# A change to a kernel

A Trainium2 kernel in raw Bass. Each change is traced through the code before it is run; then its result is given, and at the end why.

## The inputs

From the reference program:

~~~python
kernel_name = 'mk_vit_tower_d1_tok_img768_r4_592249'
~~~

The reference program's inputs, by name, type and shape:

~~~text
x: float32 [8, 3, 64, 64]
L0_tok_W0: float32 [64, 48]
L0_tok_b0: float32 [64]
L0_tok_W1: float32 [64, 192]
L0_tok_b1: float32 [64]
L0_tok_W2: float32 [64, 768]
L0_tok_b2: float32 [64]
L0_tok_Wf: float32 [192, 192]
L0_tok_bf: float32 [192]
L0_tok_idx0: int32 [4096]
L0_tok_idx1: int32 [1024]
L0_tok_idx2: int32 [256]
L0_attn_W_qkv: float32 [192, 576]
L0_attn_W_out: float32 [192, 192]
L0_attn_b_out: float32 [192]
L0_ffn_norm_scale: float32 [192]
L0_ffn_gate_w: float32 [16, 192]
L0_ffn_gate_b: float32 [16]
L0_ffn_mlp1_w: float32 [16, 768, 192]
L0_ffn_mlp1_b: float32 [16, 768]
L0_ffn_mlp2_w: float32 [16, 192, 384]
L0_ffn_mlp2_b: float32 [16, 192]
~~~

## The kernel

This version passes the check below. Parts that the changes do not touch are left out, as marked.

~~~python
import numpy as np
import concourse.bass as bass
from concourse import mybir
from contextlib import ExitStack
F32 = mybir.dt.float32
F16 = mybir.dt.float16
I32 = mybir.dt.int32
U32 = mybir.dt.uint32
ALU = mybir.AluOpType
ACT = mybir.ActivationFunctionType
AX = mybir.AxisListType
P = 128
NB, NTOK, D = 8, 256, 192
NT = NB * NTOK // P
ROWS = NB * NTOK
D1 = D - P
EMB, GP, CH = 64, 16, 3
HD = 16
NH, NH0 = D // HD, P // HD
HW = HD + 1
ND0 = NH0 * HW
NDW = NH * HW
QW = 2 * P
NE, TOPK, HID = 16, 4, 384
QT = ROWS // P
TILES = ROWS * TOPK // P + NE - 1
STEPS = TILES
RING = 8
ROWC = D1 + 5
CAP = ROWS + P
HC = HID // P
ROWW = D + NE + 1
BUFS = 4
S1 = 2.0 ** 9
S2 = 2.0 ** 9
SA = 2.0 ** 9
SQ = 2.0 ** 9
LN_EPS, RMS_EPS, ATT_EPS = 1e-5, 1e-5, 1e-6
LIMIT, ALPHA = 7.0, 1.702
SIGMAX = float(1.0 / (1.0 + np.exp(-np.float64(LIMIT * ALPHA))))
MAGIC = 1597463007.0
def build(nc, x0, x1, x2, idx, w0t, w1t, w2t, wft, bcol, wqk, wo, gw, gb, m1a, m1c, m2, sraw,
          c32, c16, p1, p2, pads, out):
    with ExitStack() as ctx:
        def sb(name, shape, dt=F32):
            return ctx.enter_context(nc.sbuf_tensor(name, shape, dt))
        def sem(name):
            return ctx.enter_context(nc.semaphore(name))
        xs = nc.dram_tensor("xs", [NE * CAP + P, ROWW], F32, kind="Internal").ap()
        acc_odd = nc.dram_tensor("acc_odd", [ROWS + P, D], F32, kind="Internal").ap()
        W1s = sb("W1s", [P, NE, 4, 2 * HID], F16)
        W2s = sb("W2s", [P, NE, 2, HC * D], F16)
        C32 = sb("C32", [P, 128 + ND0 + 16 + 2 + NE])
        C16 = sb("C16", [P, 128 * 3 + ND0 + 2 * NE + P], F16)
        srow_raw = sb("srow_raw", [P, 4])
        srow = sb("srow", [P, 3])
        ident, bmask = C32[:, 0:128], C32[:, 128:128 + ND0]
        c0 = 128 + ND0
        iota16, pcol, offcol, capb = (C32[:, c0:c0 + NE], C32[:, c0 + 16:c0 + 17], C32[:, c0 + 17:c0 + 18],
                                      C32[:, c0 + 18:c0 + 18 + NE])
        ident16, ustrict, ones16 = C16[:, 0:128], C16[:, 128:256], C16[:, 256:384]
        den16 = C16[:, 384:384 + ND0]
        base16 = C16[:, 384 + ND0:384 + ND0 + 2 * NE]
        bcol16 = C16[0:ROWC, 384 + ND0 + 2 * NE:384 + ND0 + 2 * NE + P]
        idx_sb = sb("idx_sb", [P, 42 + NT], I32)
        WF0 = sb("WF0", [P, D])
        WF1 = sb("WF1", [D1 + 1, D])
        BC = sb("BC", [P, 2])
        WA = sb("WA", [P, 2 * (QW + 2 * D) + 2 * D])
        WQK = WA[:, 0:2 * (QW + 2 * D)].rearrange("p (k n) -> p k n", k=2)
        WO = WA[:, 2 * (QW + 2 * D):2 * (QW + 2 * D) + 2 * D].rearrange("p (k n) -> p k n", k=2)
        WQK16 = sb("WQK16", [P, 4, QW + 2 * D], F16)
        GW = sb("GW", [P, 2, NE])
        GS = sb("GS", [P, 2, NE])
        GS16 = sb("GS16", [P, 4, NE], F16)
        GB = sb("GB", [P, NE])
        lz = sb("lz", [P, D])
        h_all = sb("h_all", [P, NT, D])
        RW = 11136
        R = sb("R", [P, RW])
        mark = [0]
        def carve(shape, dt=F32, parts=P):
            n = 1
            for k in shape:
                n *= k
            words = n if dt != F16 else n // 2
            a = mark[0]
            mark[0] += words
            assert mark[0] <= RW, mark[0]
            v = R[0:parts, a:a + words]
            if dt != F32:
                v = v.bitcast(dt)
            if len(shape) == 1:
                return v
            names = "abcde"[:len(shape)]
            return v.rearrange("p (" + " ".join(names) + ") -> p " + " ".join(names),
                               **{names[k]: shape[k] for k in range(len(shape))})
        G = 2 * HID
# ... lines 99 to 112 left out
        o2 = carve([64])
        W0T = carve([64], parts=48)
        W1T = carve([2, 64], parts=96)
        W2T = carve([8, 64], parts=96)
        P1 = carve([256])
        P2 = carve([512])
        mark[0] = RW - 2 * ROWS
        assert mark[0] >= x2w + 1024 + 256 + 64 + 64 + 128 + 512 + 256 + 512
        CT0 = carve([ROWS])
        CT1 = carve([ROWS], parts=D1 + 1)
        B2r = CT0[:, 0:768].rearrange("p (b n) -> p b n", b=8)
        B1r = CT0[:, 768:1536].rearrange("p (b n) -> p b n", b=8)
        B0r = G2w.rearrange("p (k b n) -> p k b n", k=2, b=8)
        CT0v = CT0.rearrange("p (b k t) -> p b k t", b=8, k=2)
        def raw(e):
            if e < NE - 2:
                return W1r[:, e + 2, 0:G], W1r[0:ROWC, e + 2, G:2 * G], W2r[:, e + 2, :]
            if e == NE - 2:
                a = 2 * 2 * D
                return hw[:, a + 192:a + 192 + G], hw[0:ROWC, a + 192 + G:a + 192 + 2 * G], hw[:, a + 192 + 2 * G:a + 192 + 2 * G + HC * D]
            return G1w, raw_c15, raw_d15
# ... lines 134 to 138 left out
        nw2 = carve([2, 3, 4])
        hn, hr = carve([2, D]), carve([2, 2, 2 * D], F16)
        tail = mark[0]
        hnT = carve([2, 3, 256], F16)
        ek, rk, phk = carve([2, D]), carve([2, D]), carve([2, 2, D])
        vx = carve([2, 2, NDW])
        eq, rq, phq = carve([2 * 256]), carve([2 * 256]), carve([2, 256])
        kvm = carve([NDW])
        assert mark[0] <= RW - 2 * ROWS
        rowb = carve([BUFS, 2, ROWW])
        rows = rowb.rearrange("p s t n -> p (s t n)").bitcast(F16).rearrange("p (s t n) -> p s t n", s=BUFS, t=2)
        att, zz = carve([2, D]), carve([2, 2 * NH])
        attT = carve([2, 256])
        tp = carve([2, D])
        g_all = carve([NT, NE])
        tpT = WA[:, 0:768].bitcast(F16).rearrange("p (s c n) -> p s c n", s=2, c=3)
        oh = WA[:, 1024:1280].rearrange("p (s t k e) -> p s t k e", s=2, t=2, k=TOPK)
        mx8, ix8 = carve([2, 8]), carve([2, 8], U32)
        ixf, ew, es = carve([2, TOPK]), carve([2, 2, TOPK]), carve([2])
        ohw = carve([2, TOPK, NE])
        Mx, Mall = carve([NT, NE], F16), carve([NB, NE], F16)
        sl_i = carve([BUFS, 8], I32)
        mark[0] = tail
        cnt_i, cnt, tt_e = carve([NE], I32), carve([6, NE]), carve([6])
        mark[0] = 4 * D
        Ct, Cb = carve([2, 3, P], F16), carve([2, P], F16, parts=67)
        sg, lin, uu, av = (carve([2, HID]) for _ in range(4))
        ah, al = carve([2, HID], F16), carve([2, HID], F16)
        yv = carve([4, D])
        tab = sb("tab", [1, 2, P], I32)
        prow = sb("prow", [1, NE], I32)
        Grw = carve([RING * ROWW])
        Gr = Grw.bitcast(F16).rearrange("p (s n) -> p s n", s=RING)
        Gr32 = Grw.rearrange("p (s n) -> p s n", s=RING)
        pairs = [ctx.enter_context(nc.psum_tensor(f"pair{k}", [P, 2, 512], F32)) for k in range(4)]
        bank = [pairs[(k + 1) // 2 % 4][:, (k + 1) % 2, :] for k in range(8)]
        kvb = pairs[1]
        hntb = bank[0][:, 0:384].bitcast(F16)
        tptb = bank[7][:, 0:384].bitcast(F16)
        l1pair = [pairs[3], pairs[2]]
        l0bank = [bank[2], bank[7]]
        trs = [bank[0][:, 0:256].bitcast(F16), bank[7][:, 0:256].bitcast(F16)]
        s_c = sem("s_consts_loaded"); s_idx = sem("s_idx_loaded"); s_lw = sem("s_level_weights_loaded")
        s_aw = sem("s_attention_weights_loaded")
        s_raw = [sem(f"s_expert_loaded{e}") for e in range(NE)]
        s_dup = sem("s_high_tails_doubled")
        s_sr = sem("s_scales_ready"); s_hi = sem("s_high_parts"); s_lo = sem("s_low_parts");
        s_g2 = sem("s_level2_gathered"); s_g1 = sem("s_level1_gathered"); s_g0 = [sem(f"s_level0_gathered{k}") for k in range(2)]
        s_by = sem("s_by_batch"); s_x = sem("s_level_matmul"); s_xe = sem("s_level_copied_by_vector"); s_xa = sem("s_level_copied_by_scalar")
        s_ms = sem("s_constants_set")
        s_h = sem("s_h_matmul"); s_he = sem("s_h_copied")
        s_dv = sem("s_vector_chain")
        s_hn = sem("s_hn"); s_hh = sem("s_hn_high"); s_hr = sem("s_hn_rows"); s_hnt = sem("s_hn_transposed"); s_hnte = sem("s_hnT_copied")
        s_kv = sem("s_kv"); s_q = sem("s_q"); s_ke = sem("s_k_parts"); s_qe = sem("s_q_parts")
        s_phk = sem("s_phi_k"); s_phq = sem("s_phi_q")
        s_stt = sem("s_state"); s_kvm = sem("s_state_masked"); s_nd = sem("s_num_den"); s_atr = sem("s_att_rows"); s_att_t = sem("s_att_transposed")
        s_att = sem("s_attT_copied"); s_o = sem("s_attention_out"); s_h2 = sem("s_h2")
        s_tp = sem("s_tp"); s_th = sem("s_high_rows"); s_tpt = sem("s_tp_transposed"); s_tpte = sem("s_tpT_copied")
        s_ga = sem("s_gate"); s_row = sem("s_rows_ready")
        s_z = sem("s_zero_rows"); s_zd = sem("s_zeros_stored")
        s_mv = sem("s_second_statistics"); s_rr = sem("s_second_roots")
        s_gs = sem("s_gate_weights_scaled"); s_gc = sem("s_gates_copied"); s_ah = sem("s_attention_weights_high"); s_al = sem("s_attention_weights_low")
        s_nx = sem("s_top_negated"); s_ex = sem("s_top_exp"); s_cb = sem("s_comb_ready")
        s_mr = sem("s_members"); s_ma = sem("s_members_summed"); s_rp = sem("s_rank"); s_ru = sem("s_rank_used"); s_sl = sem("s_slots")
        s_idr = sem("s_row_numbers"); s_sct = [sem(f"s_rows_scattered{k}") for k in range(2)]
        s_cn = sem("s_counts"); s_pr = sem("s_pad_starts"); s_pad = sem("s_pads_stored")
        s_base = sem("s_base"); s_based = sem("s_base_stored")
        s_tabt = sem("s_table_columns"); s_tabp = sem("s_table_row"); s_tab = sem("s_table_ready")
        s_gr = [sem(f"s_tile_loaded{k}") for k in range(RING)]
        s_tr = sem("s_tile_transposed"); s_tc = sem("s_tile_copied"); s_l1 = sem("s_hidden"); s_sg = sem("s_sigmoid")
        s_lin = sem("s_linear_clipped"); s_u = sem("s_gated"); s_a = sem("s_a"); s_at = sem("s_a_transposed"); s_ahi = sem("s_a_high"); s_alo = sem("s_a_low")
        s_l2 = sem("s_y"); s_y = sem("s_y_weighted"); s_sc = [sem(f"s_scattered{k}") for k in range(2)]
        s_fin = sem("s_final")
        block = ctx.enter_context(nc.Block())
        def wait(eng, s, v):
            if v > 0:
                eng.wait_ge(s, v)
        NCONST = 3 * 16
        def store_pads(eng, experts):
            eng.wait_ge(s_pr, 1)
            for e in experts:
                a = eng.value_load(prow[0:1, e:e + 1], min_val=0, max_val=NE * CAP - P)
                eng.dma_start(xs[bass.ds(a, P), :], pads).then_inc(s_pad, 16)
        @block.sync
        def _(sp):
            sp.dma_start(idx_sb[:, :], idx).then_inc(s_idx, 16)
            sp.dma_start(C32[:, :], c32).then_inc(s_c, 16)
            sp.dma_start(C16[:, :], c16).then_inc(s_c, 16)
            sp.dma_start(srow_raw[:, :], sraw).then_inc(s_c, 16)
            def load_expert(e):
                a, c, d = raw(e)
                sp.dma_start(a, m1a[e, :, :]).then_inc(s_raw[e], 16)
                sp.dma_start(c[0:D1, :], m1c[e, 0:D1, :]).then_inc(s_raw[e], 16)
                sp.dma_start(c[D1:ROWC, :], m1c[e, D1:ROWC, :]).then_inc(s_raw[e], 16)
                sp.dma_start(d, m2[e, :, :]).then_inc(s_raw[e], 16)
            for e in range(NE - 3):
                load_expert(e)
            sp.dma_start(WQK, wqk.rearrange("(k p) n -> p k n", p=P)).then_inc(s_aw, 16)
            sp.dma_start(GW[:, :, :], gw.rearrange("(k p) n -> p k n", p=P)).then_inc(s_aw, 16)
            sp.dma_start(GB[:, :], gb).then_inc(s_aw, 16)
            sp.dma_start(WO[:, 0, :], wo[0:P, :]).then_inc(s_aw, 16)
            sp.dma_start(WO[0:D1 + 1, 1, :], wo[P:D + 1, :]).then_inc(s_aw, 16)
            load_expert(NE - 3)
            load_expert(NE - 2)
            sp.wait_ge(s_by, 2)
            sp.wait_ge(s_x, 6)
            load_expert(NE - 1)
            sp.wait_ge(s_lo, NE)
            sp.dma_start(W1s[D1:P, :, 2, :], W1s[0:D1, :, 2, :]).then_inc(s_dup, 16)
            sp.wait_ge(s_z, 1)
            for t in range(NT + 1):
                sp.dma_start(acc_odd[t * P:(t + 1) * P, :], lz[:, :]).then_inc(s_zd, 16)
            sp.dma_start(out[ROWS:ROWS + P, :], lz[:, :]).then_inc(s_zd, 16)
            sp.dma_start(xs[NE * CAP:NE * CAP + P, :], pads).then_inc(s_pad, 16)
            ov = out[0:ROWS, :].rearrange("(t p) n -> p t n", p=P)
            for b in range(NB):
                sp.wait_ge(s_base, b + 1)
                sp.dma_start(ov[:, 2 * b:2 * b + 2, :], h_all[:, 2 * b:2 * b + 2, :]).then_inc(s_based, 16)
            store_pads(sp, range(0, NE // 2))
            sp.wait_ge(s_tab, 1)
            sp.wait_ge(s_pad, 16 * (NE + 1))
            for k in range(2):
                sp.wait_ge(s_sct[k], 16 * 4 * NB)
            for t in range(STEPS):
                off = sp.value_load(tab[0:1, 1, t:t + 1], min_val=0, max_val=NE * CAP)
                if t >= RING:
                    sp.wait_ge(s_sc[t % 2], 16 * ((t - RING) // 2 + 1))
                sp.dma_start(Gr32[:, t % RING, :], xs[bass.ds(off, P), :]).then_inc(s_gr[t % RING], 16)
        @block.gpsimd
        def _(po):
            po.memset(lz[:, :], 0.0).then_inc(s_z, 1)
            po.wait_ge(s_z, 1)
            po.memset(CT1[D1:D1 + 1, :], 1.0).then_inc(s_ms, 1)
            po.wait_ge(s_ms, 1)
            po.wait_ge(s_idx, 16)
            def take(dst, src, col, s):
                po.indirect_dma_start(out=dst, out_offset=None, in_=src,
                                      in_offset=bass.IndirectOffsetOnAxis(ap=idx_sb[:, col:col + 1], axis=0)).then_inc(s, 16)
            for j in range(2):
                take(G2w[:, 384 * j:384 * (j + 1)], x2, 40 + j, s_g2)
            for j in range(8):
                take(G1w[:, 96 * j:96 * (j + 1)], x1, 32 + j, s_g1)
            for k in range(2):
                for j in range(16):
                    q = 16 * k + j
                    take(G0w[:, 24 * q:24 * (q + 1)], x0, q, s_g0[k])
            po.wait_ge(s_h, 1)
            po.wait_ge(s_lo, NE)
            po.memset(vx[:, :, :, :], 1.0).then_inc(s_ms, 1)
            po.wait_ge(s_ms, 2)
            po.wait_ge(s_h, NB)
            po.memset(attT[D1:D1 + 1, 1, :], 1.0).then_inc(s_ms, 1)
            po.wait_ge(s_ms, 3)
            po.memset(Mall[:, 0, :], 0.0).then_inc(s_ma, 1)
            for b in range(NB):
                q = b % BUFS
                po.wait_ge(s_sl, b + 1)
                po.tensor_copy(rowb[:, q, :, D + NE:D + NE + 1].bitcast(I32),
                               idx_sb[:, 42 + 2 * b:42 + 2 * b + 2].rearrange("p (t n) -> p t n", n=1)).then_inc(s_idr, 1)
                po.wait_ge(s_idr, b + 1)
                for j in range(2):
                    for k in range(TOPK):
                        n = TOPK * j + k
                        wait(po, s_sct[n % 2], 16 * (4 * b + n // 2))
                        po.indirect_dma_start(out=xs, out_offset=bass.IndirectOffsetOnAxis(ap=sl_i[:, q, n:n + 1], axis=0),
                                              in_=rowb[:, q, j, :], in_offset=None).then_inc(s_sct[n % 2], 16)
            po.wait_ge(s_tab, 1)
            for k in range(2):
                po.wait_ge(s_sct[k], 16 * 4 * NB)
            po.memset(Cb[D1:67, :, :], 1.0).then_inc(s_ms, 1)
            po.wait_ge(s_zd, 16 * (NT + 2))
            po.wait_ge(s_based, 16 * NB)
            for t in range(STEPS):
                po.wait_ge(s_y, t + 1)
                wait(po, s_sc[t % 2], 16 * (t // 2))
                li = Gr32[:, t % RING, D + NE:D + NE + 1].bitcast(I32)
                po.indirect_dma_start(out=(out, acc_odd)[t % 2], out_offset=bass.IndirectOffsetOnAxis(ap=li, axis=0),
                                      in_=yv[:, t % 4, :], in_offset=None, compute_op=ALU.add).then_inc(s_sc[t % 2], 16)
            for k in range(2):
                po.wait_ge(s_sc[k], 16 * ((STEPS + 1 - k) // 2))
            po.dma_start(out[0:ROWS, :], acc_odd[0:ROWS, :], accum_op=ALU.add, max_dma_last_dim=4096).then_inc(s_fin, 16)
            po.wait_ge(s_fin, 16)
        chain = {}
        def link(eng, ins):
            chain["n"] = chain.get("n", 0) + 1
            ins.then_inc(s_dv, 1)
            eng.wait_ge(s_dv, chain["n"])
        @block.vector
        def _(ve):
# ... lines 328 to 330 left out
            def low(e):
                a, c, d = raw(e)
                ve.wait_ge(s_hi, e + 1)
                ve.scalar_tensor_tensor(out=W1s[:, e, 1, :], in0=a, scalar=srow[:, 0:1],
                                        in1=W1s[:, e, 0, :], op0=ALU.mult, op1=ALU.subtract)
                ve.scalar_tensor_tensor(out=W1s[0:ROWC, e, 3, :], in0=c, scalar=srow[0:ROWC, 1:2],
                                        in1=W1s[0:ROWC, e, 2, :], op0=ALU.mult, op1=ALU.subtract)
                ve.scalar_tensor_tensor(out=W2s[:, e, 1, :], in0=d, scalar=S2,
                                        in1=W2s[:, e, 0, :], op0=ALU.mult, op1=ALU.subtract).then_inc(s_lo, 1)
            def copy_split(dst, k, n, h):
                ve.wait_ge(s_x, n)
                ve.tensor_copy(dst[:, :, 4 * k:4 * k + 4, :],
                               bank[k][0:96, :].rearrange("p (b h g) -> p h b g", b=4, h=h)).then_inc(s_xe, 1)
            def by_batch0(k):
                ve.wait_ge(s_by, 1)
                ve.wait_ge(s_g0[k], 16 * 16)
                ve.tensor_copy(B0r[:, k].rearrange("p b (j c) -> p j b c", j=16), G0[:, k]).then_inc(s_by, 1)
            def copy_x0(k):
                ve.wait_ge(s_x, 15 + 4 * k)
                ve.tensor_copy(X0T[:, 0, :], bank[0][0:48, :]).then_inc(s_xe, 1)
            def copy_level0(k):
                ve.wait_ge(s_x, 16 + 4 * k)
                ve.tensor_scalar(CT0v[0:EMB, 0:4, k, :], l0bank[0][0:EMB, :].rearrange("p (b t) -> p b t", b=4),
                                 BC[0:EMB, 0:1], None, ALU.add).then_inc(s_xe, 1)
# ... lines 355 to 398 left out
            def rsqrt(y, v, s0):
                link(ve, ve.tensor_scalar(y.bitcast(I32), v.bitcast(I32), -0.5, MAGIC, ALU.mult, ALU.add))
                for _ in range(3):
                    link(ve, ve.scalar_tensor_tensor(out=s0, in0=y, scalar=-0.5, in1=v, op0=ALU.mult, op1=ALU.mult))
                    link(ve, ve.tensor_tensor(s0, s0, y, ALU.mult))
                    link(ve, ve.scalar_tensor_tensor(out=y, in0=s0, scalar=1.5, in1=y, op0=ALU.add, op1=ALU.mult))
# ... lines 405 to 415 left out
            def normalise(b):
                p = b % 2
                wait(ve, s_hr, b)
                for j in range(2):
                    t = 2 * b + j
                    ins = ve.tensor_scalar(hn[:, j, :], h_all[:, t, :], mv[:, t, 0:1], rs1[:, t:t + 1],
                                           ALU.subtract, ALU.mult)
                ins.then_inc(s_hn, 1)
            def low_normal(b):
                p = b % 2
                ve.wait_ge(s_hh, b + 1)
                ve.tensor_tensor(hr[:, p, :, D:D + D1], hn[:, :, P:D], hr[:, p, :, P:D], ALU.subtract)
                ve.tensor_tensor(hr[:, p, :, D + D1:2 * D], hn[:, :, 0:P], hr[:, p, :, 0:P], ALU.subtract).then_inc(s_hr, 1)
            def phi_k(b):
                p = b % 2
                ve.wait_ge(s_ke, b + 1)
                wait(ve, s_stt, b - 1)
                ve.scalar_tensor_tensor(out=phk[:, p, :, :], in0=ek, scalar=1.0, in1=rk,
                                        op0=ALU.min, op1=ALU.add).then_inc(s_phk, 1)
            def phi_q(b):
                p = b % 2
                ve.wait_ge(s_qe, b + 1)
                wait(ve, s_nd, b)
                ve.scalar_tensor_tensor(out=phq.rearrange("p k n -> p (k n)"), in0=eq, scalar=1.0, in1=rq,
                                        op0=ALU.min, op1=ALU.add).then_inc(s_phq, 1)
            def mask_state(b):
                p = b % 2
                ve.wait_ge(s_stt, b + 1)
                wait(ve, s_nd, b)
                ve.tensor_tensor(kvm[:, 0:ND0], bank[4][:, 0:ND0], bmask, ALU.mult)
                ve.tensor_tensor(kvm[0:D1, ND0:NDW], bank[4][0:D1, ND0:NDW], bmask[0:D1, 0:NDW - ND0],
                                 ALU.mult).then_inc(s_kvm, 1)
# ... lines 448 to 484 left out
            def second_norm(b):
                p = b % 2
                ve.wait_ge(s_rr, b + 1)
                wait(ve, s_th, b)
                for j in range(2):
                    ins = ve.tensor_scalar(tp[:, j, :], h_all[:, 2 * b + j, :], mv2[:, 2 * b + j, 0:1],
                                           rr[:, p, 1, j:j + 1], ALU.subtract, ALU.mult)
                ins.then_inc(s_tp, 1)
            def low_rows(b):
                ve.wait_ge(s_th, b + 1)
                r2 = rows[:, b % BUFS, :, :]
                ve.tensor_tensor(r2[:, :, D:D + D1], tp[:, :, P:D], r2[:, :, P:D], ALU.subtract)
                ve.tensor_tensor(r2[:, :, D + D1:2 * D], tp[:, :, 0:P], r2[:, :, 0:P], ALU.subtract).then_inc(s_row, 1)
            def gates(b):
                ve.wait_ge(s_ga, b + 1)
                ve.scalar_tensor_tensor(out=g_all[:, 2 * b:2 * b + 2, :],
                                        in0=bank[7][:, 384:416].rearrange("p (t e) -> p t e", t=2), scalar=1.0 / SQ,
                                        in1=GB[:, :].rearrange("p (t e) -> p t e", t=1).broadcast_to([P, 2, NE]),
                                        op0=ALU.mult, op1=ALU.add).then_inc(s_gc, 1)
            full = [P, 2, TOPK, NE]
            def choose(b):
# ... lines 506 to 518 left out
                with nc.allow_low_precision(reason="sums of zeros and one one are exact"):
                    ve.tensor_reduce(Mx[:, 2 * b:2 * b + 2, :], oh[:, p].rearrange("p t k e -> p t e k"), AX.X,
                                     ALU.add).then_inc(s_mr, 1)
                if b < NB - 1:
# ... lines 523 to 527 left out
            def weights(b):
                p = b % 2
                ve.wait_ge(s_ex, b + 1)
                link(ve, ve.tensor_reduce(es[:, :], ew[:, p, :, :], AX.X, ALU.add))
                link(ve, ve.reciprocal(es[:, :], es[:, :]))
                link(ve, ve.scalar_tensor_tensor(out=ew[:, p, :, :], in0=ew[:, p, :, :], scalar=1.0 / (SA * S2),
                                                 in1=es[:, :].rearrange("p (t k) -> p t k", k=1).broadcast_to([P, 2, TOPK]),
                                                 op0=ALU.mult, op1=ALU.mult))
                link(ve, ve.tensor_tensor(ohw[:, :, :, :], oh[:, p],
                                          ew[:, p, :, :].rearrange("p t (k e) -> p t k e", e=1).broadcast_to(full), ALU.mult))
                ve.tensor_reduce(rowb[:, b % BUFS, :, D:D + NE], ohw[:, :, :, :].rearrange("p t k e -> p t e k"), AX.X,
                                 ALU.add).then_inc(s_cb, 1)
                ve.wait_ge(s_cb, b + 1)
            def slots(b):
                p = b % 2
                ve.wait_ge(s_rp, b + 1)
                ranks = bank[5][:, 416:416 + 2 * NE].rearrange("p (t k e) -> p t k e", t=2, k=1).broadcast_to(full)
                ve.tensor_tensor(ohw[:, :, :, :], oh[:, p], ranks, ALU.mult).then_inc(s_ru, 1)
                ve.wait_ge(s_ru, b + 1)
                with nc.allow_low_precision(reason="whole numbers below 65536"):
                    ve.tensor_reduce(sl_i[:, b % BUFS, :].rearrange("p (t k) -> p t k", t=2), ohw[:, :, :, :], AX.X,
                                     ALU.add).then_inc(s_sl, 1)
                ve.wait_ge(s_sl, b + 1)
# ... lines 551 to 621 left out
            def gated(t):
                p = t % 2
                ve.wait_ge(s_l1, t + 1)
                ve.tensor_scalar(lin[:, p, :], bank[2 + 2 * p][:, 0:HID], (LIMIT + 1) * S1, (1 - LIMIT) * S1,
                                 ALU.min, ALU.max).then_inc(s_lin, 1)
                ve.wait_ge(s_sg, t + 1)
                ve.wait_ge(s_lin, t + 1)
                ve.scalar_tensor_tensor(out=uu[:, p, :], in0=bank[1 + 2 * p][:, 0:HID], scalar=LIMIT * S1,
                                        in1=lin[:, p, :], op0=ALU.min, op1=ALU.mult).then_inc(s_u, 1)
            def times_sigmoid(t):
                p = t % 2
                ve.wait_ge(s_u, t + 1)
                ve.scalar_tensor_tensor(out=av[:, p, :], in0=sg[:, p, :], scalar=SIGMAX, in1=uu[:, p, :],
                                        op0=ALU.min, op1=ALU.mult).then_inc(s_a, 1)
            def low_half(t):
                p = t % 2
                ve.wait_ge(s_ahi, t + 1)
                ve.scalar_tensor_tensor(out=al[:, p, :], in0=bank[6][:, 0:HID], scalar=SA / (S1 * S1),
                                        in1=ah[:, p, :], op0=ALU.mult, op1=ALU.subtract).then_inc(s_alo, 1)
# ... lines 641 to 648 left out
        def _(ac):
# ... lines 650 to 654 left out
            def high(e):
                a, c, d = raw(e)
                ac.wait_ge(s_raw[e], 64)
                wait(ac, s_lo, e - 1)
                ac.activation(W1s[:, e, 0, :], a, ACT.Copy, scale=srow[:, 0:1])
                ac.activation(W1s[0:ROWC, e, 2, :], c, ACT.Copy, scale=srow[0:ROWC, 2:3])
                ac.activation(W2s[:, e, 0, :], d, ACT.Copy, scale=S2).then_inc(s_hi, 1)
            def copy_level2(k):
                ac.wait_ge(s_x, 7 + k)
                ac.activation(CT1[0:EMB, 512 * k:512 * k + 512], bank[3 + k % 2][0:EMB, :], ACT.Identity,
                              bias=BC[0:EMB, 1:2]).then_inc(s_xa, 1)
            def copy_level1(k):
                ac.wait_ge(s_x, 11 + k)
                ac.activation(CT0[EMB:P, 512 * k:512 * k + 512].rearrange("p (j n) -> p j n", j=2),
                              l1pair[k % 2][EMB:P, :, 0:256], ACT.Identity, bias=BC[EMB:P, 0:1]).then_inc(s_xa, 1)
            def copy_x0(k):
                ac.wait_ge(s_x, 17 + 4 * k)
                ac.activation(X0T[:, 1, :], bank[1][0:48, :], ACT.Copy).then_inc(s_xa, 1)
            def copy_level0(k):
                ac.wait_ge(s_x, 18 + 4 * k)
                ac.activation(CT0v[0:EMB, 4:8, k, :], l0bank[1][0:EMB, :].rearrange("p (b t) -> p b t", b=4),
                              ACT.Identity, bias=BC[0:EMB, 0:1]).then_inc(s_xa, 1)
# ... lines 677 to 692 left out
            ac.wait_ge(s_aw, 16 * 5)
            ac.activation(WQK16[:, 0, :], WQK[:, 0, :], ACT.Copy, scale=SQ)
            ac.activation(WQK16[:, 2, :], WQK[:, 1, :], ACT.Copy, scale=SQ)
            ac.wait_ge(s_gs, 1)
            ac.activation(GS16[:, 0, :], GS[:, 0, :], ACT.Copy, scale=SQ)
            ac.activation(GS16[:, 2, :], GS[:, 1, :], ACT.Copy, scale=SQ).then_inc(s_ah, 1)
            high(13)
            high(14)
# ... lines 701 to 703 left out
            def copy_h(b):
                ac.wait_ge(s_h, b + 1)
                if b == 2:
                    ac.wait_ge(s_lo, NE - 1)
                ac.activation(h_all[:, 2 * b:2 * b + 2, :], bank[4 + b % 4][:, 0:2 * D].rearrange("p (t n) -> p t n", t=2),
                              ACT.Copy).then_inc(s_he, 1)
            def high_normal(b):
                p = b % 2
                ac.wait_ge(s_hn, b + 1)
                wait(ac, s_hnt, b - 1)
                ac.activation(hr[:, p, :, 0:D], hn, ACT.Copy).then_inc(s_hh, 1)
            def copy_hnT(b):
                p = b % 2
                ac.wait_ge(s_hnt, b + 1)
                wait(ac, s_q, b - 1)
                ac.activation(hnT[:, p, :, :].rearrange("p c n -> p (c n)"), hntb, ACT.Copy).then_inc(s_hnte, 1)
            def kv_parts(b):
                p = b % 2
                ac.wait_ge(s_kv, b + 1)
                wait(ac, s_phk, b)
                wait(ac, s_stt, b - 1)
                ac.activation(ek, kvb[:, :, 0:D], ACT.Exp, scale=1.0 / SQ)
                ac.activation(rk, kvb[:, :, 0:D], ACT.Relu, scale=1.0 / SQ)
                for j in range(2):
                    ins = ac.activation(vx[:, p, j, :].rearrange("p (h w) -> p h w", w=HW)[:, :, 0:HD],
                                        kvb[:, j, D:2 * D].rearrange("p (h d) -> p h d", d=HD), ACT.Copy, scale=1.0 / SQ)
                ins.then_inc(s_ke, 1)
            def q_parts(b):
                ac.wait_ge(s_q, b + 1)
                wait(ac, s_phq, b)
                ac.activation(eq, bank[3], ACT.Exp, scale=1.0 / SQ)
                ac.activation(rq, bank[3], ACT.Relu, scale=1.0 / SQ).then_inc(s_qe, 1)
            def copy_attT(b):
                ac.wait_ge(s_att_t, b + 1)
                wait(ac, s_o, b)
                ac.activation(attT[:, 0, :], bank[6][:, 0:256], ACT.Copy)
                ac.activation(attT[0:D1, 1, :], bank[6][0:D1, 256:512], ACT.Copy).then_inc(s_att, 1)
            def high_rows(b):
                p = b % 2
                ac.wait_ge(s_tp, b + 1)
                for k in range(2):
                    wait(ac, s_sct[k], 16 * 4 * (b - BUFS + 1))
                ac.activation(rows[:, b % BUFS, :, 0:D], tp, ACT.Copy).then_inc(s_th, 1)
            def copy_tpT(b):
                p = b % 2
                ac.wait_ge(s_tpt, b + 1)
                wait(ac, s_ga, b - 1)
                ac.activation(tpT[:, p, :, :].rearrange("p c n -> p (c n)"), tptb, ACT.Copy).then_inc(s_tpte, 1)
            def base(b):
                p = b % 2
                for j in range(2):
                    h = h_all[:, 2 * b + j, :]
                    ins = ac.activation(h, h, ACT.Identity, scale=nw2[:, p, 2, j:j + 1], bias=nw2[:, p, 1, j:j + 1])
                ins.then_inc(s_base, 1)
            def exp_top(b):
                ac.wait_ge(s_nx, b + 1)
                ac.activation(ew[:, b % 2, :, :], ew[:, b % 2, :, :], ACT.Exp).then_inc(s_ex, 1)
# ... lines 761 to 766 left out
            copy_hnT(0)
            ac.wait_ge(s_ms, 2)
            kv_parts(0)
            q_parts(0)
            ac.wait_ge(s_ms, 3)
            for s in range(NB):
                if s + 2 < NB:
# ... lines 774 to 786 left out
                    base(s - 1)
            copy_tpT(NB - 2)
            exp_top(NB - 3)
            high_rows(NB - 1)
            base(NB - 1)
            copy_tpT(NB - 1)
            exp_top(NB - 2)
            exp_top(NB - 1)
            store_pads(ac, range(NE // 2, NE))
            ac.wait_ge(s_ms, 4)
            def copy_tile(t):
                p = t % 2
                ac.wait_ge(s_tr, t + 1)
                ac.activation(Ct[:, p, :, :], trs[p][:, 0:384].rearrange("p (c t) -> p c t", c=3), ACT.Copy)
                ac.activation(Cb[0:D1, p, :], trs[p][0:D1, 128:256], ACT.Copy).then_inc(s_tc, 1)
            def sigmoid(t):
                p = t % 2
                ac.wait_ge(s_l1, t + 1)
                ac.activation(sg[:, p, :], bank[1 + 2 * p][:, 0:HID], ACT.Sigmoid, scale=ALPHA / S1).then_inc(s_sg, 1)
            def high_half(t):
                p = t % 2
                ac.wait_ge(s_at, t + 1)
                ac.activation(ah[:, p, :], bank[6][:, 0:HID], ACT.Copy, scale=SA / (S1 * S1)).then_inc(s_ahi, 1)
            def weighted(t):
                e = ac.value_load(tab[0:1, 0, t:t + 1], min_val=0, max_val=NE - 1)
                ac.wait_ge(s_l2, t + 1)
                if t >= 4:
                    ac.wait_ge(s_sc[t % 2], 16 * ((t - 4) // 2 + 1))
                ac.activation(yv[:, t % 4, :], bank[5][:, 0:D], ACT.Copy,
                              scale=Gr32[:, t % RING, bass.ds(e + D, 1)]).then_inc(s_y, 1)
            for t in range(-3, STEPS):
                if t + 3 < STEPS:
                    copy_tile(t + 3)
                if 0 <= t + 2 < STEPS:
                    sigmoid(t + 2)
                if 0 <= t + 1 < STEPS:
                    high_half(t + 1)
                if 0 <= t:
                    weighted(t)
        @block.tensor
        def _(pe):
            mm = pe.matmul
# ... lines 829 to 850 left out
            for k in range(4):
                wait(pe, s_xa, k - 1)
                g = slice(32 * k, 32 * k + 32)
                mm(bank[3 + k % 2][0:EMB, :], o2[g, :], P2[g, :], start=True, stop=True).then_inc(s_x, 1)
            pe.wait_ge(s_xe, 6)
            for k in range(4):
                pe.wait_ge(s_xa, 4 + max(k - 1, 0))
                for j in range(2):
                    g = slice(64 * j, 64 * j + 64)
                    ins = mm(l1pair[k % 2][EMB:P, j, 0:256], o1[g, k, :], P1[g, :], start=True, stop=True)
                ins.then_inc(s_x, 1)
            for k in range(2):
                pe.wait_ge(s_by, 3 + k)
                for q in range(2):
# ... lines 865 to 869 left out
                    else:
                        pe.wait_ge(s_xa, 9 + 2 * k)
                    mm(l0bank[q][0:EMB, :], W0T, X0T[:, q, :], start=True, stop=True).then_inc(s_x, 1)
            pe.wait_ge(s_xe, 10)
            pe.wait_ge(s_xa, 8)
# ... lines 875 to 884 left out
            def hn_transposes(b):
                p = b % 2
                pe.wait_ge(s_hr, b + 1)
                wait(pe, s_hnte, b)
                for j in range(2):
                    for c in range(3):
                        ins = pe.transpose(hntb[:, 256 * c + P * j:256 * c + P * (j + 1)],
                                           hr[:, p, j, P * c:P * (c + 1)], ident16)
                ins.then_inc(s_hnt, 1)
            def tp_transposes(b):
                p = b % 2
                pe.wait_ge(s_row, b + 1)
                wait(pe, s_gc, b)
                for j in range(2):
                    for c in range(3):
                        ins = pe.transpose(tptb[:, 256 * c + P * j:256 * c + P * (j + 1)],
                                           rows[:, b % BUFS, j, P * c:P * (c + 1)], ident16)
                ins.then_inc(s_tpt, 1)
            def kv(b):
                p = b % 2
# ... lines 905 to 951 left out
            def att_transposes(b):
                p = b % 2
                pe.wait_ge(s_atr, b + 1)
                wait(pe, s_h2, b)
                for j in range(2):
                    pe.transpose(bank[6][:, P * j:P * (j + 1)], att[:, j, 0:P], ident)
                    ins = pe.transpose(bank[6][0:D1, 256 + P * j:256 + P * (j + 1)], att[:, j, P:D], ident)
                ins.then_inc(s_att_t, 1)
            def project(b):
                p = b % 2
                pe.wait_ge(s_att, b + 1)
                for j in range(2):
                    t = slice(P * j, P * (j + 1))
                    o = bank[6][:, D * j:D * (j + 1)]
                    mm(o, attT[:, 0, t], WO[:, 0, :], start=True, stop=False)
                    ins = mm(o, attT[0:D1 + 1, 1, t], WO[0:D1 + 1, 1, :], start=False, stop=True)
                ins.then_inc(s_o, 1)
            def gate(b):
                p = b % 2
                pe.wait_ge(s_tpte, b + 1)
                for j in range(2):
                    t = slice(P * j, P * (j + 1))
# ... lines 974 to 980 left out
            def keep_busy(n):
                for _ in range(n):
                    mm(bank[1], ident16, W2s[:, 0, 0, 0:512], start=True, stop=True)
            def ranks(b):
# ... lines 985 to 990 left out
                for j in range(2):
                    mm(o[:, NE * j:NE * (j + 1)], ones16, Mall[:, b, :], start=False, stop=False)
                mm(o[:, NE:2 * NE], ones16, Mx[:, 2 * b, :], start=False, stop=True).then_inc(s_rp, 1)
            def counts():
                pe.wait_ge(s_mr, NB)
                pe.wait_ge(s_ma, 2 * NB - 1)
                pe.wait_ge(s_qe, NB)
                o = bank[3][:, 0:NE]
                mm(o, ones16, Mall[:, NB - 1, :], start=True, stop=False)
                mm(o, ones16, Mx[:, NT - 2, :], start=False, stop=False)
                mm(o, ones16, Mx[:, NT - 1, :], start=False, stop=True).then_inc(s_cn, 1)
            for b in range(6):
                embed(b)
# ... lines 1004 to 1041 left out
            ranks(NB - 1)
            keep_busy(8)
            pe.wait_ge(s_tabt, 1)
            for k in range(2):
                ins = mm(bank[2][0:1, P * k:P * (k + 1)], tt_e[:, 1 + k:2 + k], ident, start=True, stop=True)
            ins.then_inc(s_tabp, 1)
            keep_busy(40)
            pe.wait_ge(s_dup, 16)
            pe.wait_ge(s_tab, 1)
            def tile_transposes(t):
                pe.wait_ge(s_gr[t % RING], 16 * (t // RING + 1))
                wait(pe, s_tc, t - 1)
                for c in range(3):
                    ins = pe.transpose(trs[t % 2][:, P * c:P * (c + 1)], Gr[:, t % RING, P * c:P * (c + 1)], ident16)
                ins.then_inc(s_tr, 1)
            def expert(t):
                return bass.ds(pe.value_load(tab[0:1, 0, t:t + 1], min_val=0, max_val=NE - 1), 1)
            experts = {}
            def hidden(t):
                p = t % 2
                e = experts[t]
                pe.wait_ge(s_tc, t + 1)
                wait(pe, s_u, t - 1)
                for m in range(2):
                    o = bank[1 + m + 2 * p][:, 0:HID]
                    c = slice(HID * m, HID * (m + 1))
                    mm(o, Ct[:, p, 0, :], W1s[:, e, 0, c], start=True, stop=False)
                    mm(o, Ct[:, p, 2, :], W1s[:, e, 0, c], start=False, stop=False)
                    mm(o, Ct[:, p, 0, :], W1s[:, e, 1, c], start=False, stop=False)
                    mm(o, Ct[:, p, 1, :], W1s[:, e, 2, c], start=False, stop=False)
                    ins = mm(o, Cb[0:67, p, :], W1s[0:67, e, 3, c], start=False, stop=True)
                ins.then_inc(s_l1, 1)
            def hidden_transposes(t):
                pe.wait_ge(s_a, t + 1)
                wait(pe, s_alo, t)
                for m in range(HC):
                    ins = pe.transpose(bank[6][:, P * m:P * (m + 1)], av[:, t % 2, P * m:P * (m + 1)], ident)
                ins.then_inc(s_at, 1)
            def down(t):
                p = t % 2
                e = experts.pop(t)
                pe.wait_ge(s_alo, t + 1)
                wait(pe, s_y, t)
                k = 0
                for m in range(HC):
                    for a, w in ((ah, 0), (al, 0), (ah, 1)):
                        mm(bank[5][:, 0:D], a[:, p, P * m:P * (m + 1)], W2s[:, e, w, D * m:D * (m + 1)],
                           start=k == 0, stop=False)
                        k += 1
                mm(bank[5][:, 0:D], bcol16, W1s[0:ROWC, e, 3, 0:D], start=False, stop=True).then_inc(s_l2, 1)
            experts[0] = expert(0)
            for t in range(-3, STEPS):
                if t + 3 < STEPS:
                    tile_transposes(t + 3)
                if 0 <= t + 2 < STEPS:
                    hidden(t + 2)
                if 0 < t + 3 < STEPS:
                    experts[t + 3] = expert(t + 3)
                if 0 <= t + 1 < STEPS:
                    hidden_transposes(t + 1)
                if 0 <= t:
                    down(t)
def kernel(x, L0_tok_W0, L0_tok_b0, L0_tok_W1, L0_tok_b1, L0_tok_W2, L0_tok_b2, L0_tok_Wf, L0_tok_bf,
# ... lines 1105 to 1111 left out
    A = _np.asarray
# ... lines 1113 to 1118 left out
    i2 = A(L0_tok_idx2).reshape(16, 8, 2).transpose(1, 0, 2).reshape(128, 2)
    ids = _np.arange(ROWS, dtype=i0.dtype).reshape(NT, P).T
    idx = _np.concatenate([i0, i1, i2, ids], axis=1)
    wft = _np.concatenate([A(L0_tok_Wf).T, A(L0_tok_bf)[None]], axis=0)
# ... lines 1123 to 1150 left out
    c32[:, c0 + 18:c0 + 18 + NE] = CAP * _np.arange(NE)
    c16 = _np.zeros((P, 384 + ND0 + 2 * NE + P), _np.float16)
    c16[:, 0:128] = _np.eye(P)
    c16[:, 128:256] = r[:, None] < r[None, :]
# ... lines 1155 to 1162 left out
    def interpolation(n):
        pos = _np.clip((_np.arange(NTOK, dtype=f32) + f32(0.5)) * f32(n / NTOK) - f32(0.5), 0, n - 1)
        lo = _np.floor(pos).astype(_np.int32)
        hi = _np.minimum(lo + 1, n - 1)
        w = (pos - lo).astype(f32)
        m = _np.zeros((n, NTOK), f32)
        _np.add.at(m, (lo, _np.arange(NTOK)), 1 - w)
        _np.add.at(m, (hi, _np.arange(NTOK)), w)
        return m
    p1 = _np.tile(interpolation(64), (2, 1))
    m16 = interpolation(16)
    p2 = _np.zeros((P, 512), f32)
    for q in range(8):
        p2[16 * q:16 * q + 16, 256 * (q % 2):256 * (q % 2) + 256] = m16
    pads = _np.zeros((P, ROWW), f32)
    pads[:, D + NE] = (ROWS + r).astype(_np.int32).view(f32)
    arrays = {"x0": x0, "x1": x1, "x2": x2, "idx": idx, "w0t": A(L0_tok_W0).T, "w1t": A(L0_tok_W1).T,
              "w2t": A(L0_tok_W2).T, "wft": wft, "bcol": bcol, "wqk": wqk, "wo": wo,
              "gw": gw, "gb": gb, "m1a": m1[:, 0:P], "m1c": m1c, "m2": m2,
              "sraw": sraw, "c32": c32, "c16": c16, "p1": p1, "p2": p2, "pads": pads}
    arrays = {k: _np.ascontiguousarray(v) for k, v in arrays.items()}
    nc = _bacc.Bacc("TRN2", target_bir_lowering=False, num_devices=1)
    aps = {k: nc.dram_tensor(f"in_{k}", v.shape, _mybir.dt.from_np(v.dtype), kind="ExternalInput").ap()
           for k, v in arrays.items()}
    out = nc.dram_tensor("out", (ROWS + P, D), F32, kind="ExternalOutput").ap()
    build(nc, out=out, **aps)
    got = _run(nc, [{f"in_{k}": v for k, v in arrays.items()}], core_ids=[0])
    return got.results[0]["out"][0:ROWS].reshape(NB, NTOK, D)
~~~

## The check

Each version is built for the chip and then run in the instruction-level simulator with its race detector on. The run must end, and the outputs must be finite and agree with the reference within bounds. A version can fail by a data race, a semaphore race, a deadlock, NaN or inf, wrong values, a read of memory that it has not written, or a refusal by the build. The simulator fills memory that was never written with NaN and refuses most reads of bytes that still belong to an earlier tile. The race detector takes semaphore waits and drains, with what follows from them, as order. Queue order serves between TensorE's matmuls and transposes, except in the row-tile case below; on another engine it does not order a compute instruction's write after an earlier compute instruction's read, whatever the distance. It also counts as data races, when nothing orders them, two engines on one PSUM bank and 32-partition quadrant, reads included; two matmuls from different row tiles of one tiling mode into one bank and quadrant; and two Pool instructions in which different Q7 cores both read or both write the same 16 partitions, the cores being counted from each operand's start partition. A wait on an engine's compute instruction covers its earlier compute instructions. Most reads of SBUF or PSUM bytes last written under another tensor's name are refused, padding included.

## Change 1, to the kernel above

~~~diff
--- before.py
+++ after.py
@@ -26,10 +26,13 @@
 TILES = ROWS * TOPK // P + NE - 1
 STEPS = TILES
 RING = 8
+CRING = 4
 ROWC = D1 + 5
 CAP = ROWS + P
 HC = HID // P
-ROWW = D + NE + 1
+CW = 2 * P
+ROWW = CW + 2 * NE
+ONE = 2 * D + D1
 BUFS = 4
 S1 = 2.0 ** 9
 S2 = 2.0 ** 9
@@ -161,15 +164,13 @@
         mark[0] = tail
         cnt_i, cnt, tt_e = carve([NE], I32), carve([6, NE]), carve([6])
         mark[0] = 4 * D
-        Ct, Cb = carve([2, 3, P], F16), carve([2, P], F16, parts=67)
+        Ct = carve([CRING, 4, P], F16)
         sg, lin, uu, av = (carve([2, HID]) for _ in range(4))
         ah, al = carve([2, HID], F16), carve([2, HID], F16)
         yv = carve([4, D])
         tab = sb("tab", [1, 2, P], I32)
         prow = sb("prow", [1, NE], I32)
-        Grw = carve([RING * ROWW])
-        Gr = Grw.bitcast(F16).rearrange("p (s n) -> p s n", s=RING)
-        Gr32 = Grw.rearrange("p (s n) -> p s n", s=RING)
+        Gw = carve([RING, NE + 1])
         pairs = [ctx.enter_context(nc.psum_tensor(f"pair{k}", [P, 2, 512], F32)) for k in range(4)]
         bank = [pairs[(k + 1) // 2 % 4][:, (k + 1) % 2, :] for k in range(8)]
         kvb = pairs[1]
@@ -177,7 +178,6 @@
         tptb = bank[7][:, 0:384].bitcast(F16)
         l1pair = [pairs[3], pairs[2]]
         l0bank = [bank[2], bank[7]]
-        trs = [bank[0][:, 0:256].bitcast(F16), bank[7][:, 0:256].bitcast(F16)]
         s_c = sem("s_consts_loaded"); s_idx = sem("s_idx_loaded"); s_lw = sem("s_level_weights_loaded")
         s_aw = sem("s_attention_weights_loaded")
         s_raw = [sem(f"s_expert_loaded{e}") for e in range(NE)]
@@ -205,7 +205,7 @@
         s_base = sem("s_base"); s_based = sem("s_base_stored")
         s_tabt = sem("s_table_columns"); s_tabp = sem("s_table_row"); s_tab = sem("s_table_ready")
         s_gr = [sem(f"s_tile_loaded{k}") for k in range(RING)]
-        s_tr = sem("s_tile_transposed"); s_tc = sem("s_tile_copied"); s_l1 = sem("s_hidden"); s_sg = sem("s_sigmoid")
+        s_ct = [sem(f"s_tile_transposed{k}") for k in range(CRING)]; s_l1 = sem("s_hidden"); s_sg = sem("s_sigmoid")
         s_lin = sem("s_linear_clipped"); s_u = sem("s_gated"); s_a = sem("s_a"); s_at = sem("s_a_transposed"); s_ahi = sem("s_a_high"); s_alo = sem("s_a_low")
         s_l2 = sem("s_y"); s_y = sem("s_y_weighted"); s_sc = [sem(f"s_scattered{k}") for k in range(2)]
         s_fin = sem("s_final")
@@ -263,7 +263,12 @@
                 off = sp.value_load(tab[0:1, 1, t:t + 1], min_val=0, max_val=NE * CAP)
                 if t >= RING:
                     sp.wait_ge(s_sc[t % 2], 16 * ((t - RING) // 2 + 1))
-                sp.dma_start(Gr32[:, t % RING, :], xs[bass.ds(off, P), :]).then_inc(s_gr[t % RING], 16)
+                sp.dma_start(Gw[:, t % RING, :], xs[bass.ds(off, P), CW:CW + NE + 1]).then_inc(s_gr[t % RING], 16)
+                if t >= CRING:
+                    sp.wait_ge(s_l1, t - CRING + 1)
+                for c in range(4):
+                    sp.dma_start(Ct[:, t % CRING, c, :], xs[bass.ds(off, P), D1 * c:D1 * (c + 1)].bitcast(F16),
+                                 transpose=True).then_inc(s_ct[t % CRING], 16)
         @block.gpsimd
         def _(po):
             po.memset(lz[:, :], 0.0).then_inc(s_z, 1)
@@ -289,11 +294,15 @@
             po.wait_ge(s_h, NB)
             po.memset(attT[D1:D1 + 1, 1, :], 1.0).then_inc(s_ms, 1)
             po.wait_ge(s_ms, 3)
+            po.memset(rows[:, :, :, ONE + 4:2 * CW], 0.0)
+            po.memset(rowb[:, :, :, CW + NE + 1:ROWW], 0.0)
+            po.memset(rows[:, :, :, ONE:ONE + 4], 1.0).then_inc(s_ms, 1)
+            po.wait_ge(s_ms, 4)
             po.memset(Mall[:, 0, :], 0.0).then_inc(s_ma, 1)
             for b in range(NB):
                 q = b % BUFS
                 po.wait_ge(s_sl, b + 1)
-                po.tensor_copy(rowb[:, q, :, D + NE:D + NE + 1].bitcast(I32),
+                po.tensor_copy(rowb[:, q, :, CW + NE:CW + NE + 1].bitcast(I32),
                                idx_sb[:, 42 + 2 * b:42 + 2 * b + 2].rearrange("p (t n) -> p t n", n=1)).then_inc(s_idr, 1)
                 po.wait_ge(s_idr, b + 1)
                 for j in range(2):
@@ -305,13 +314,13 @@
             po.wait_ge(s_tab, 1)
             for k in range(2):
                 po.wait_ge(s_sct[k], 16 * 4 * NB)
-            po.memset(Cb[D1:67, :, :], 1.0).then_inc(s_ms, 1)
             po.wait_ge(s_zd, 16 * (NT + 2))
             po.wait_ge(s_based, 16 * NB)
             for t in range(STEPS):
                 po.wait_ge(s_y, t + 1)
+                po.wait_ge(s_gr[t % RING], 16 * (t // RING + 1))
                 wait(po, s_sc[t % 2], 16 * (t // 2))
-                li = Gr32[:, t % RING, D + NE:D + NE + 1].bitcast(I32)
+                li = Gw[:, t % RING, NE:NE + 1].bitcast(I32)
                 po.indirect_dma_start(out=(out, acc_odd)[t % 2], out_offset=bass.IndirectOffsetOnAxis(ap=li, axis=0),
                                       in_=yv[:, t % 4, :], in_offset=None, compute_op=ALU.add).then_inc(s_sc[t % 2], 16)
             for k in range(2):
@@ -535,7 +544,7 @@
                                                  op0=ALU.mult, op1=ALU.mult))
                 link(ve, ve.tensor_tensor(ohw[:, :, :, :], oh[:, p],
                                           ew[:, p, :, :].rearrange("p t (k e) -> p t k e", e=1).broadcast_to(full), ALU.mult))
-                ve.tensor_reduce(rowb[:, b % BUFS, :, D:D + NE], ohw[:, :, :, :].rearrange("p t k e -> p t e k"), AX.X,
+                ve.tensor_reduce(rowb[:, b % BUFS, :, CW:CW + NE], ohw[:, :, :, :].rearrange("p t k e -> p t e k"), AX.X,
                                  ALU.add).then_inc(s_cb, 1)
                 ve.wait_ge(s_cb, b + 1)
             def slots(b):
@@ -743,6 +752,7 @@
                 ac.wait_ge(s_tp, b + 1)
                 for k in range(2):
                     wait(ac, s_sct[k], 16 * 4 * (b - BUFS + 1))
+                ac.activation(rows[:, b % BUFS, :, 2 * D:2 * D + D1], tp[:, :, P:D], ACT.Copy)
                 ac.activation(rows[:, b % BUFS, :, 0:D], tp, ACT.Copy).then_inc(s_th, 1)
             def copy_tpT(b):
                 p = b % 2
@@ -793,12 +803,6 @@
             exp_top(NB - 2)
             exp_top(NB - 1)
             store_pads(ac, range(NE // 2, NE))
-            ac.wait_ge(s_ms, 4)
-            def copy_tile(t):
-                p = t % 2
-                ac.wait_ge(s_tr, t + 1)
-                ac.activation(Ct[:, p, :, :], trs[p][:, 0:384].rearrange("p (c t) -> p c t", c=3), ACT.Copy)
-                ac.activation(Cb[0:D1, p, :], trs[p][0:D1, 128:256], ACT.Copy).then_inc(s_tc, 1)
             def sigmoid(t):
                 p = t % 2
                 ac.wait_ge(s_l1, t + 1)
@@ -810,13 +814,12 @@
             def weighted(t):
                 e = ac.value_load(tab[0:1, 0, t:t + 1], min_val=0, max_val=NE - 1)
                 ac.wait_ge(s_l2, t + 1)
+                ac.wait_ge(s_gr[t % RING], 16 * (t // RING + 1))
                 if t >= 4:
                     ac.wait_ge(s_sc[t % 2], 16 * ((t - 4) // 2 + 1))
                 ac.activation(yv[:, t % 4, :], bank[5][:, 0:D], ACT.Copy,
-                              scale=Gr32[:, t % RING, bass.ds(e + D, 1)]).then_inc(s_y, 1)
+                              scale=Gw[:, t % RING, bass.ds(e, 1)]).then_inc(s_y, 1)
             for t in range(-3, STEPS):
-                if t + 3 < STEPS:
-                    copy_tile(t + 3)
                 if 0 <= t + 2 < STEPS:
                     sigmoid(t + 2)
                 if 0 <= t + 1 < STEPS:
@@ -1048,28 +1051,22 @@
             keep_busy(40)
             pe.wait_ge(s_dup, 16)
             pe.wait_ge(s_tab, 1)
-            def tile_transposes(t):
-                pe.wait_ge(s_gr[t % RING], 16 * (t // RING + 1))
-                wait(pe, s_tc, t - 1)
-                for c in range(3):
-                    ins = pe.transpose(trs[t % 2][:, P * c:P * (c + 1)], Gr[:, t % RING, P * c:P * (c + 1)], ident16)
-                ins.then_inc(s_tr, 1)
             def expert(t):
                 return bass.ds(pe.value_load(tab[0:1, 0, t:t + 1], min_val=0, max_val=NE - 1), 1)
             experts = {}
             def hidden(t):
                 p = t % 2
                 e = experts[t]
-                pe.wait_ge(s_tc, t + 1)
+                pe.wait_ge(s_ct[t % CRING], 64 * (t // CRING + 1))
                 wait(pe, s_u, t - 1)
                 for m in range(2):
                     o = bank[1 + m + 2 * p][:, 0:HID]
                     c = slice(HID * m, HID * (m + 1))
-                    mm(o, Ct[:, p, 0, :], W1s[:, e, 0, c], start=True, stop=False)
-                    mm(o, Ct[:, p, 2, :], W1s[:, e, 0, c], start=False, stop=False)
-                    mm(o, Ct[:, p, 0, :], W1s[:, e, 1, c], start=False, stop=False)
-                    mm(o, Ct[:, p, 1, :], W1s[:, e, 2, c], start=False, stop=False)
-                    ins = mm(o, Cb[0:67, p, :], W1s[0:67, e, 3, c], start=False, stop=True)
+                    mm(o, Ct[:, t % CRING, 0, :], W1s[:, e, 0, c], start=True, stop=False)
+                    mm(o, Ct[:, t % CRING, 2, :], W1s[:, e, 0, c], start=False, stop=False)
+                    mm(o, Ct[:, t % CRING, 0, :], W1s[:, e, 1, c], start=False, stop=False)
+                    mm(o, Ct[:, t % CRING, 1, :], W1s[:, e, 2, c], start=False, stop=False)
+                    ins = mm(o, Ct[0:67, t % CRING, 3, :], W1s[0:67, e, 3, c], start=False, stop=True)
                 ins.then_inc(s_l1, 1)
             def hidden_transposes(t):
                 pe.wait_ge(s_a, t + 1)
@@ -1091,8 +1088,6 @@
                 mm(bank[5][:, 0:D], bcol16, W1s[0:ROWC, e, 3, 0:D], start=False, stop=True).then_inc(s_l2, 1)
             experts[0] = expert(0)
             for t in range(-3, STEPS):
-                if t + 3 < STEPS:
-                    tile_transposes(t + 3)
                 if 0 <= t + 2 < STEPS:
                     hidden(t + 2)
                 if 0 < t + 3 < STEPS:
@@ -1175,7 +1170,8 @@
     for q in range(8):
         p2[16 * q:16 * q + 16, 256 * (q % 2):256 * (q % 2) + 256] = m16
     pads = _np.zeros((P, ROWW), f32)
-    pads[:, D + NE] = (ROWS + r).astype(_np.int32).view(f32)
+    pads.view(_np.float16)[:, ONE:ONE + 4] = 1
+    pads[:, CW + NE] = (ROWS + r).astype(_np.int32).view(f32)
     arrays = {"x0": x0, "x1": x1, "x2": x2, "idx": idx, "w0t": A(L0_tok_W0).T, "w1t": A(L0_tok_W1).T,
               "w2t": A(L0_tok_W2).T, "wft": wft, "bcol": bcol, "wqk": wqk, "wo": wo,
               "gw": gw, "gb": gb, "m1a": m1[:, 0:P], "m1c": m1c, "m2": m2,
~~~

### Trace

1. The hunks, in order.
- Constants: CRING=4, CW=256 words, ROWW 209→288, ONE=2*192+64=448 (fp16 column).
- Carves: Cb goes, Ct becomes [4,4,128] fp16, Grw becomes Gw [8,17] fp32. `trs` (banks 0 and 7) goes.
- Semaphores: s_tr and s_tc go; four s_ct come.
- SP: each trip loads Gw, then issues four transposing DMAs into Ct.
- Pool: three new memsets of rows/rowb (third increments s_ms). Row number moves to word CW+NE. Cb memset goes; a wait on s_gr is added.
- Vector: gate weights go to CW:CW+NE.
- Scalar: one more copy in high_rows; copy_tile and its `s_ms` 4 wait go; weighted waits on s_gr.
- PE: tile_transposes goes; hidden waits on s_ct.
- Host: pads gets ones and a moved row number.

2. Row layout. A row is 288 words, 576 fp16 columns. High part 0:192 and low tails 192:256, low heads 256:384 (low_rows), high tails 384:448 (new copy), ones 448:452, zeros 452:512. Words 256:272 are gates, 272 the row number, 273:288 zeros. Is any scattered byte unwritten? None remains. Host pads are zeros with ones and the number, 288 wide, so pad rows are complete too.

3. Do the transposed chunks match the old operands? Source `D1 * c:D1 * (c + 1)` is 64 words, 128 fp16 columns. Chunk 0 is the high heads, 1 high tails over low tails, 2 low heads, 3 high tails then ones at rows 64..67. hidden uses `Ct[0:67, t % CRING, 3, :]`, matching the old Cb: 64 tails and three ones. Same five products, same weights.

4. New Pool memsets. rowb may lie over CT0/CT1 (from word 7040). Can a memset hit CT while PE reads it? `po.wait_ge(s_h, NB)` stands before, so all embed matmuls are done; `s_lo` NE was awaited earlier too. Pool alone issues the scatters, after its `wait_ge(s_ms, 4)`, which covers all three memsets. Other engines write disjoint columns: rows 0:448 and words 256:272. All start at partition 0, each core on its own partitions. No other shown line waits on s_ms 4.

5. Space in R. rowb grows from 1672 to 2304 words. From rowb through sl_i: 2304+384+48+512+384+256+32+8+16+2+128+128+64+32=4298. Before it: nw2 24, hn 384, hr 768, hnT to kvm 4860, sum 6036, plus carves in lines left out (134–138). 11136-4298-6036 leaves 802 words for those. They seem to be small statistics (mv, mv2, rs1, rr), but the total cannot be formed. att, attT, tp and what follows move up 632 words, still within the CT area. ACT enters its main loop after `s_ms` 3, hence after s_h NB. For att the deciding order (divide and the PE schedule) is left out.

6. Expert-phase carve: Ct 768..1792, sg/lin/uu/av to 4864, ah/al to 5632, yv to 6400, Gw to 6536. It is shorter than before (7560). The SP DMA now writes words 768..1792, where hr, hnT, cnt or tt_e may have been. Is that ordered? SP waits for `s_tab` 1, and tt_e was read by PE before s_tabp, which the table follows. SP has also waited s_base NB, s_pad and all s_sct; the scatters follow s_sl, s_rp and so PE's last ranks, after the hr and hnT readers. Gw over rowb is covered by s_sct.

7. Ct slots. t=0: DMAs raise s_ct[0] to 64; hidden(0) waits 64. t=4: SP waits s_l1≥1, hidden(0) complete; then hidden(4) waits 128. t=5: s_l1≥2, slot 1. Last trip: TILES=2048*4/128+15=79, so t=78, slot 2, s_l1≥75, and hidden(78) waits 64*20=1280; slot 2 gets t=2,6,...,78, which is 20 loads. Four DMAs share a semaphore, but only the full total is awaited and the next four are held by s_l1, so no partial count can satisfy a wait.

8. Gw slots. t=8 waits s_sc[0]≥16, scatter 0, itself after s_y 1, so weighted(0) has read. Both readers wait `16 * (t // RING + 1)` themselves, replacing the order that PE used to pass on. Closed.

9. Does the SP queue deadlock? Trip t needs scatter t-8 and hidden(t-4). down(t-8) follows hidden(t-6) on PE; hidden(t-4) needs only s_ct(t-4), issued earlier, and s_u(t-5), which follows hidden(t-5). No need points forward.

10. Waits lost with copy_tile. ACT's `value_load(tab...)` in weighted precedes its s_l2 wait. Does s_tab still reach it? sigmoid(0) comes earlier in the queue and waits s_l1≥1, which follows s_ct, which follows SP's s_tab wait. PE keeps its own `s_tab` wait before its loads. For banks 1–4, PE's s_tab wait follows the Vector's reads of tables and counts; banks 0 and 7 lose their users.

11. high_rows: the added copy precedes the incrementing one on ACT and follows the s_sct slot waits. s_th thus covers it, and second_norm waits on s_th before rewriting tp.

12. Legality of the transposes. The Trainium skill asks for a HWDGE issuer, an SBUF destination, a 2-byte dtype, partitions in sixteens and 32-byte alignment. SP, SBUF, fp16 and 128×128 hold. Ct begins 3072 bytes into R, slots step 1024 bytes and chunks 256, all multiples of 32; R's own start depends on the allocator. The source has a register row offset and a bitcast from F32; whether the builder accepts that with transpose is not shown. The skill warns of two transposing streams silently corrupting; only SP transposes, and the Pool DMAs are plain gathers, scatters or accumulates.

13. Weighing. No printed line yields a race, a hang or a wrong operand. Remaining risks are the builder on a dynamic bitcast transpose source and the unseen carves. The riskiest new access is the SP write into Ct, closed by `sp.wait_ge(s_l1, t - CRING + 1)` and by the full-count s_ct wait in hidden. The forecast is a pass.

Verdict before the run: it passes the check (chance of passing: 72 in 100).

### Result

The version passed the check. It also gave the right result on a Trainium2 chip.

## Why change 1 passed

A near version failed with a data race:

~~~text
RaceCondition: Single-core race (core 0)
WRITE(R) without proper synchronization with prior op READ(R) which is Activation instruction #197, but this WRITE is only synchronized with Activation instructions through #196.
Prior Instruction I-6790 : ACT Activation out=[dt.float16@R_set+14952:[[22272, 128], [512, 2], [1, 64]]] in=[dt.float32@R_set+9380:[[11136, 128], [192, 2], [1, 64]], 0, 1, 0] func=ActivationFunctionType.Copy  update:S[s_high_tails]++1
[cut]
~~~

From that version to this one (the hunks that bear on the fault; 3 others are left out):

~~~diff
--- before.py
+++ after.py
@@ -193,5 +194,5 @@
         s_stt = sem("s_state"); s_kvm = sem("s_state_masked"); s_nd = sem("s_num_den"); s_atr = sem("s_att_rows"); s_att_t = sem("s_att_transposed")
         s_att = sem("s_attT_copied"); s_o = sem("s_attention_out"); s_h2 = sem("s_h2")
-        s_tp = sem("s_tp"); s_th = sem("s_high_rows"); s_tail = sem("s_high_tails"); s_tpt = sem("s_tp_transposed"); s_tpte = sem("s_tpT_copied")
+        s_tp = sem("s_tp"); s_th = sem("s_high_rows"); s_tpt = sem("s_tp_transposed"); s_tpte = sem("s_tpT_copied")
         s_ga = sem("s_gate"); s_row = sem("s_rows_ready")
         s_z = sem("s_zero_rows"); s_zd = sem("s_zeros_stored")
@@ -301,5 +303,4 @@
                 q = b % BUFS
                 po.wait_ge(s_sl, b + 1)
-                po.wait_ge(s_tail, b + 1)
                 po.tensor_copy(rowb[:, q, :, CW + NE:CW + NE + 1].bitcast(I32),
                                idx_sb[:, 42 + 2 * b:42 + 2 * b + 2].rearrange("p (t n) -> p t n", n=1)).then_inc(s_idr, 1)
@@ -752,6 +753,6 @@
                 for k in range(2):
                     wait(ac, s_sct[k], 16 * 4 * (b - BUFS + 1))
+                ac.activation(rows[:, b % BUFS, :, 2 * D:2 * D + D1], tp[:, :, P:D], ACT.Copy)
                 ac.activation(rows[:, b % BUFS, :, 0:D], tp, ACT.Copy).then_inc(s_th, 1)
-                ac.activation(rows[:, b % BUFS, :, 2 * D:2 * D + D1], tp[:, :, P:D], ACT.Copy).then_inc(s_tail, 1)
             def copy_tpT(b):
                 p = b % 2
~~~

The easiest place to break is the reuse of `tp`. `second_norm` rewrites it on the Vector engine for the next batch, and its printed wait for the Scalar engine's reads is `wait(ve, s_th, b)`. The change adds a second Scalar reader, the copy of `tp[:, :, P:D]`. It stands before the copy that ends in `.then_inc(s_th, 1)`, and by the check's rule a wait on an engine's compute instruction covers its earlier compute instructions. So the s_th wait covers both reads.

The near version had the two copies the other way round. Its tail copy came after the s_th increment and raised s_tail, on which only Pool waited before the scatter. The message names that copy as Activation #197: it updates `s_high_tails` and reads two 64-column runs of a 192-wide fp32 buffer in R. The write was ordered only through #196, likely the s_th copy. The printed part of the message does not name the writer; it is likely `second_norm` of a following batch. The Pool wait protected the scatter's read of the row, not `tp`.

The other new reuse is Ct. `sp.wait_ge(s_l1, t - CRING + 1)` holds each slot until its matmuls end, and `hidden` waits for the full 64 per load, as the Trainium skill's DMA page requires.

The trace in hindsight. Step 11 decided it: the added copy precedes the s_th increment that `second_norm` awaits. Step 9 is false in two places. "hidden(t-4) needs only s_ct(t-4)" and s_u leaves out its predecessors on the PE queue, such as down(t-7), which waits s_y ≥ t-7. "s_u(t-5), which follows hidden(t-5)" is wrong too: `wait(pe, s_u, t - 1)` there asks for a count of t-5, reached by gated(t-6), which follows hidden(t-6). Neither points forward, so its conclusion stands. Steps 5 and 10 rested partly on left-out lines. The result settles step 5's space doubt and step 12's doubt whether the builder takes a transposing DMA with a register offset and a bitcast source.

To carry over. When a second reader of a reused buffer is added on the same engine, check that it stands before the instruction whose increment the buffer's next writer awaits; a semaphore awaited only by the consumer of the copy's output does not protect its input, unless the next writer is itself ordered after that consumer's wait.
